# A change to a kernel

A Trainium2 kernel in raw Bass for eight cores. Each change is traced through the code before it is run; then its result is given, and at the end why.

## The inputs

From the reference program:

~~~python
kernel_name = 'mk_adaln_d1_jaxref_2048_691d61'
~~~

The reference program's inputs, by name, type and shape, before any split over the cores:

~~~text
L0_attn_x: float32 [4, 2048, 2048]
L0_attn_Wq: float32 [2048, 2048]
L0_attn_Wk: float32 [2048, 2048]
L0_attn_Wv: float32 [2048, 2048]
L0_attn_Wg: float32 [2048, 48]
L0_attn_Wo: float32 [2048, 2048]
L0_ffn_w_gating: float32 [2, 2048, 8192]
L0_ffn_w_linear: float32 [8192, 2048]
L0_c: float32 [4, 2048]
L0_wmod: float32 [2048, 12288]
~~~

## The kernel

This version passes the check below. Parts that the changes do not touch are left out, as marked.

~~~python
import numpy as np
import ml_dtypes
import concourse.bass as bass
import concourse.mybir as mybir
from concourse.bass_utils import run_bass_kernel_spmd
F32 = mybir.dt.float32
BF16 = mybir.dt.bfloat16
U8 = mybir.dt.uint8
ALU = mybir.AluOpType
AF = mybir.ActivationFunctionType
AX = mybir.AxisListType
BF = ml_dtypes.bfloat16
H, HD, D, NT, OT = 16, 128, 2048, 2048, 1024
NDC = 16
NHC = 64
KAPPA = float(HD) ** -0.5
INVIS = -2097152.0
THR_MIN = -1048576.0
CUR = 4194304.0
KEEP = 2.0 ** 127
EPS = 1e-5
def _cmp_row(b):
    return 32 * (b // 8) + 16 + b % 8
def _blocks(s):
    own = [2 * j + s for j in range(8)]
    oth = [2 * j for j in range(8)] if s == 1 else [15] + [2 * j - 1 for j in range(1, 8)]
    return own, oth
def _perm_ids(s):
    own, oth = _blocks(s)
    return np.concatenate([np.arange(b * 128, b * 128 + 128) for b in own + oth])
def _consts_for_parity(s):
# ... lines 32 to 37 left out
    c["cosk"] = np.tile(ck, (2, 1)).astype(BF)
# ... lines 39 to 56 left out
    Z = np.zeros((128, 128), np.float32)
# ... lines 58 to 62 left out
MOD_ORDER = [x for dc in range(16) for x in (16 + dc, dc)] + list(range(32, 96))
def _stage(ins):
    x = np.asarray(ins["L0_attn_x"], dtype=np.float32)
    def f32(n):
        return np.asarray(ins[n], np.float32)
# ... lines 68 to 107 left out
SLOTS = _slots()
NSL = len(SLOTS)
LAST_OF_G = {max(i for i, s in enumerate(SLOTS) if s[0] == g): g for g in range(2)}
BAND = {5 * g + k: [(jl, a, 8 * a + jl) for jl, a in b]
        for g in range(2) for k, b in enumerate([[(0, 0)], [(0, 1)], [(1, 0), (3, 0)],
                                                 [(1, 1), (3, 1)], [(2, 0), (2, 1)]])}
BSEQ = {p: k for k, p in enumerate(sorted(BAND))}
TRI_SEQ = {p: k for k, p in enumerate(p for p in sorted(BAND) if BAND[p][0][1] == 0)}
PV_AT = {4: [("W", 0), ("W", 1), ("W", 2), ("W", 3)], 5: [("W", 4), ("D", 0), ("D", 1)],
         6: [("D", 2), ("D", 3)], 7: [("D", 4)],
         9: [("W", 5), ("W", 6)], 10: [("W", 7), ("W", 8), ("W", 9)],
         11: [("D", 5), ("D", 6)], 12: [("D", 7), ("D", 8)], 13: [("D", 9), ("D", 10)],
         14: [("D", 11), ("D", 12)], 15: [("D", 13)], 16: [("D", 14)], 17: [("D", 15)],
         18: [("D", 16)], 19: [("D", 17)]}
G_END = {0: 7, 1: 19}
PV_FIRST = {3: [("W", 0), ("W", 1)], 4: [("W", 2), ("W", 3)], 5: [("W", 4)],
            7: [("D", 0), ("D", 1)], 8: [("D", 2), ("D", 3), ("D", 4)],
            10: [("W", 5), ("W", 6)], 11: [("W", 7), ("W", 8), ("W", 9)],
            12: [("D", 5), ("D", 6)], 13: [("D", 7), ("D", 8)], 14: [("D", 9), ("D", 10)],
            15: [("D", 11), ("D", 12)], 16: [("D", 13), ("D", 14)], 17: [("D", 15)],
            18: [("D", 16)], 19: [("D", 17)]}
G_END_FIRST = {0: 8, 1: 19}
MASK_AT = {}
for _p in range(NSL):
    MASK_AT.setdefault((2, 3, 4, 4, 5, 6, 7, 8)[_p] if _p < 8 else _p, []).append(_p)
MASK_FIRST = {5: [0], 6: [1, 2], 7: [3, 4], 8: [5, 6, 7, 8]}
MASK_FIRST.update({p: [p] for p in range(9, NSL)})
NP, NM = 8, 8
N_MM = {"Q": 16, "K": 16, "V": 64}
COST = {"Q": 1.0, "K": 1.0, "V": 0.26}
LATE_V = [("V", H - 1, 1), ("V", H - 1, 3)]
LATE_SLOTS = 5
def _long_tiles(h):
    n = h + 1
    if n == H:
        return LATE_V
    qk = [("Q", n, 0), ("Q", n, 1), ("K", n, 0), ("K", n, 1), ("K", n, 2), ("K", n, 3)]
    if n == H - 1:
        return qk + [("V", n, 0), ("V", n, 2)]
    return qk + [("V", n, 0), ("V", n, 1), ("V", n, 2), ("V", n, 3)]
def _small_at(h):
    n = h + 1
    at = {1 if h < H - 1 else LATE_SLOTS + 1: [("VC", h, 0)], 11: [("OT", h, 0)]}
    if h < 12:
        at[6 if h else 8] = [("MG", h, 0)]
        at[9 if h else 12] = [("MG", h, 1)]
    if h == 0:
        at[3] = [("T", 0, 0), ("T", 0, 1)]
    if h >= 1:
        at[5] = [("OT", h - 1, 1)]
    if n < H:
        at[14] = [("SC", n, 0)]
        at[17] = [("T", n, 0), ("T", n, 1)]
    return at
MG_OF = [("MG", c * 24 // 64 // 2, c * 24 // 64 % 2) for c in range(64)]
MG_BLOCKS = {t: [c for c in range(64) if MG_OF[c] == t] for t in MG_OF}
def _pace(h):
    tiles = _long_tiles(h)
    slow = 2 if h == H - 2 else 1
    costs = [COST[t[0]] * (slow if t[0] == "V" else 1) for t in tiles for _ in range(N_MM[t[0]])]
    ends = [int(x) for x in np.cumsum([N_MM[t[0]] for t in tiles])]
    total = sum(costs)
    nsl = NSL if h < H - 1 else LATE_SLOTS
    counts, done_at, i, acc = [], {}, 0, 0.0
    for p in range(NSL):
        n0 = i
        while i < len(costs) and (acc < total * (p + 1) / nsl - 1e-6 or p >= nsl - 1):
            acc += costs[i]
            i += 1
        counts.append(i - n0)
        done_at[p] = [t for t, en in zip(tiles, ends) if n0 < en <= i]
    return counts, done_at
PACE = [_pace(h) for h in range(H)]
SMALL = [_small_at(h) for h in range(H)]
def _tiles_at(h, p):
    small = SMALL[h].get(p, [])
    return ([t for t in small if t[0] == "T"] + PACE[h][1][p] +
            [t for t in small if t[0] != "T"])
START_TILES = [("Q", 0, 0), ("Q", 0, 1), ("K", 0, 0), ("K", 0, 1), ("K", 0, 2), ("K", 0, 3),
               ("V", 0, 0), ("V", 0, 1), ("GT", 0, 0), ("V", 0, 2), ("V", 0, 3),
               ("SC", 0, 0)]
PE_ORDER = list(START_TILES)
for _h in range(H):
    for _p in range(NSL):
        PE_ORDER.append(("S", _h, _p))
        PE_ORDER += _tiles_at(_h, _p)
PE_ORDER.append(("OT", H - 1, 1))
F_TILES = [t for t in PE_ORDER if t[0] != "S"]
F_NO = {t: i for i, t in enumerate(F_TILES)}
ACT_KINDS = ("Q", "K", "V", "VC", "OT", "T", "GT", "SC")
DVE_KINDS = ("MG", "SC")
ACT_NO, DVE_NO = {}, {}
for _t in F_TILES:
    if _t[0] in ACT_KINDS:
        ACT_NO[_t] = len(ACT_NO) + 1
    if _t[0] in DVE_KINDS:
        DVE_NO[_t] = len(DVE_NO) + 1
START_BANK = {("K", 0, 0): 0, ("K", 0, 1): 1, ("K", 0, 2): 2, ("K", 0, 3): 3,
              ("Q", 0, 0): 4, ("Q", 0, 1): 5}
F_BANK, F_BEFORE = {}, {}
_kf, _ks, _held = 0, 0, {}
for _t in PE_ORDER:
    if _t in START_BANK:
        F_BANK[_t] = START_BANK[_t]
    elif _t[0] in ("Q", "K", "V"):
        F_BANK[_t] = 6 + _kf % 2
        _kf += 1
    else:
        F_BANK[_t] = 4 + _ks % 2
        _ks += 1
    F_BEFORE[_t] = _held.get(F_BANK[_t])
    _held[F_BANK[_t]] = _t
def _rope_pos(h):
    return {7: [0], 10: [1], 13: [2]} if h < H - 1 else {}
WO_EARLY, WO_FROM = 6, 12
WO_COUNT = [0 if p < WO_FROM else WO_EARLY * 16 * (p - WO_FROM + 1) // (NSL - WO_FROM)
            - WO_EARLY * 16 * (p - WO_FROM) // (NSL - WO_FROM) for p in range(NSL)]
_cum = [sum(WO_COUNT[:p + 1]) for p in range(NSL)]
WO_DONE = {p: [u for u in range(WO_EARLY) if (_cum[p - 1] if p else 0) < 16 * (u + 1) <= _cum[p]]
           for p in range(NSL)}
_ot = F_BANK[("OT", H - 1, 1)]
WO_BANK = [6 + u % 2 if u < 8 else (9 - _ot, _ot, 6, 7)[u % 4] for u in range(32)]
WO_PRIOR = [max([v for v in range(u) if WO_BANK[v] == WO_BANK[u]], default=None) for u in range(32)]
STAT_AT = {}
_v = 0
for _u in range(8, 32):
    STAT_AT[_u] = []
    for _ in range(2):
        if _v <= _u - 2:
            STAT_AT[_u].append(_v)
            _v += 1
STAT_AT[32] = list(range(_v, 32))
UP_ORDER = [(hc, hf) for hf in range(2) for hc in range(4)] + \
           [(hc, hf) for hc in range(4, NHC) for hf in range(2)]
UP_NO = {u: k for k, u in enumerate(UP_ORDER)}
MOD_SLOT = [i % 8 for i in range(32)] + [(0, 1, 8, 9)[i % 4] for i in range(64)]
MOD_AFTER = {3: 0, 6: 1, 9: 2, 12: 3, 15: 4}
MOD_VAL, MOD_PRIOR = [], []
_cnt, _lastin = {}, {}
for _i, _s in enumerate(MOD_SLOT):
    _cnt[_s] = _cnt.get(_s, 0) + 16
    MOD_VAL.append(_cnt[_s])
    MOD_PRIOR.append(_lastin.get(_s))
    _lastin[_s] = _i
def build_nc():
    nc = bass.Bass("TRN2", target_bir_lowering=False)
    def din(name, shape, dt=F32):
        return nc.dram_tensor(name, list(shape), dt, kind="ExternalInput").ap()
    xtok = din("xtok", (NT, D))
    xoT = din("xoT", (128, NDC, OT))
    wqkv = din("wqkv", (H, 128, 3, NDC, 128))
    wo = din("wo", (NDC, 128, NDC, 128))
    wg = din("wg", (128, NDC, 48))
    wu = din("wu", (NHC, 128, 2, NDC, 128))
    wl = din("wl", (NDC, 128, NHC, 128))
    wmod = din("wmod", (96, 128, NDC, 128))
    cT = din("cT", (128, 16))
    cos_c = din("cosk", (128, NT), BF16)
    sin_c = din("sink", (128, NT), BF16)
    ident_c = din("ident", (128, 128), BF16)
    am_c = din("ameans", (128, 256), BF16)
    cmpadd_c = din("cmpadd", (128, 256), BF16)
# ... lines 270 to 272 left out
    outT = nc.dram_tensor("outT", [D, OT], F32, kind="ExternalOutput").ap()
    x2_dr = nc.dram_tensor("x2_dr", [128, NDC, OT], F32, kind="Internal").ap()
# ... lines 275 to 293 left out
    init_rdy = sem("init_rdy")
    f_full, f_evA, f_evV = sem("f_full"), sem("f_evA"), sem("f_evV")
    s_full, p_rdy, p_used = sem("s_full"), sem("p_rdy"), sem("p_used")
    pw_rdy, pw_used, tri_k = sem("pw_rdy"), sem("pw_used"), sem("tri_k")
# ... lines 298 to 300 left out
    pc_rdy, rank_k, tin_rdy = sem("pc_rdy"), sem("rank_k"), sem("tin_rdy")
    wo_ps, x2_rdy, x2b_rdy, sq_rdy, sq_free = (
        sem("wo_ps"), sem("x2_rdy"), sem("x2b_rdy"), sem("sq_rdy"), sem("sq_free"))
    mod2_k, mod2_rdy, var_k, var_rdy, ln2_a, rstd_rdy, mr_rdy = (
        sem("mod2_k"), sem("mod2_rdy"), sem("var_k"), sem("var_rdy"), sem("ln2_a"),
        sem("rstd_rdy"), sem("mr_rdy"))
    t1_k, t2_rdy, h2_rdy = sem("t1_k"), sem("t2_rdy"), sem("h2_rdy")
    up_ps, gel_rdy, act_rdy = sem("up_ps"), sem("gel_rdy"), sem("act_rdy")
    dn_ps, wl_used, res_rdy = sem("dn_ps"), sem("wl_used"), sem("res_rdy")
    AMAX = 210688
    arena = nc.alloc_sbuf_tensor("ARENA", [128, AMAX], U8)
    PS = nc.alloc_psum_tensor("PS", [128, 8, 512], F32)
    def V_(off, shape, dt):
        per = int(np.prod(shape[1:])) * mybir.dt.size(dt)
        assert off % 32 == 0 and off + per <= AMAX, (off, per)
        ap = arena[0:shape[0], off:off + per].bitcast(dt)
        if len(shape) > 2:
            names = [f"d{i}" for i in range(1, len(shape))]
            ap = ap.rearrange("p (" + " ".join(names) + ") -> p " + " ".join(names),
                              **{n: shape[i + 1] for i, n in enumerate(names)})
        return ap
    A, B, C, DD = 0, 65536, 131072, 163840
# ... lines 323 to 360 left out
    PW = V_(SC0 + 10496, [128, 4, 2, 128], BF16)
    SM = SC0 + 12800
# ... lines 363 to 375 left out
    XN_OFF = [B + 12288, B + 16384, B + 20480, B + 57472]
    xn = [V_(o, [128, D], BF16) for o in XN_OFF]
    WM_OFF = [DD + 16384 + 4096 * i for i in range(4)] + [B + 45184, B + 28672, B + 49280, B + 53376]
    WM_OFF += [C + 12288, C + 28672]
    wm_sb = [V_(o, [128, NDC, 128], BF16) for o in WM_OFF]
    WO_OFF = [DD + 16384, DD + 20480, A, A + 4096] + [A + 4096 * dc for dc in range(4, NDC)]
# ... lines 382 to 395 left out
    WL_OFF = [DD + 8192 * i for i in range(4)] + [C + 8192 * i for i in range(4)]
    wl_sb = [V_(o, [128, 32, 128], BF16) for o in WL_OFF]
    x2r = V_(SC0, [128, 2, OT], F32)
    def act_at(hc):
        return act_lo[:, hc, :] if hc < 32 else act_hi[:, hc - 32, :]
    def bank(b):
        return PS[:, b, :]
    OALL = PS[:, 0:4, :]
    NF = len(F_TILES)
    def sync_program(e):
        e.dma_start(out=csb, in_=cT).then_inc(c0_ld, 16)
        e.dma_start(out=ident, in_=ident_c).then_inc(c0_ld, 16)
        def load_x(t):
            if t >= 4:
                e.wait_ge(xn_rdy, t - 3)
            e.dma_start(out=x_sb[:, t % 4, :], in_=xtok[t * 128:(t + 1) * 128, :]
                        ).then_inc(x_ld[t % 4], 16)
# ... lines 413 to 418 left out
        def load_xo(dc):
            e.dma_start(out=x2[:, dc, :], in_=xoT[:, dc, :]).then_inc(xo_ld[dc], 16)
        def swap(p):
            h, i = p // 3, p % 3
            second = ("Q", h, 1) if i == 0 else ("K", h, 2 * i - 1)
            e.wait_ge(f_evA, ACT_NO[second])
            if p >= 2:
                e.wait_ge(rope_done, p - 1)
            e.dma_start(out=swp[0:64, p % 2, :], in_=raw[64:128, p % 2, :]
                        ).then_inc(sw_ld[p % 2], 16)
            e.dma_start(out=swp[64:128, p % 2, :], in_=raw[0:64, p % 2, :]
                        ).then_inc(sw_ld[p % 2], 16)
        for h in range(H):
            if h == H - 1:
                e.wait_ge(f_full, F_NO[("V", H - 2, 3)] + 1)
                for dc in range(3):
                    load_xo(dc)
            for i in range(3):
                swap(3 * h + i)
        e.wait_ge(f_full, F_NO[("V", H - 1, 3)] + 1)
        for dc in range(3, 6):
            load_xo(dc)
# ... lines 441 to 444 left out
        load_xo(8)
        e.wait_ge(f_full, NF)
        for dc in range(9, NDC):
            load_xo(dc)
        for u in range(32):
            hf, dc = u // 16, u % 16
            e.wait_ge(x2_rdy, u + 1)
            e.dma_start(out=x2_dr[:, dc, hf * 512:(hf + 1) * 512],
                        in_=x2[:, dc, hf * 512:(hf + 1) * 512]).then_inc(x2_st, 16)
        e.wait_ge(x2_st, 32 * 16)
        e.wait_ge(h2_rdy, 32)
        outv = outT.rearrange("(c p) t -> p c t", p=128)
        def load_x2r(dc):
            if dc >= 2:
                e.wait_ge(out_st[dc % 2], 16 * (dc // 2))
            e.dma_start(out=x2r[:, dc % 2, :], in_=x2_dr[:, dc, :]).then_inc(x2r_ld[dc % 2], 16)
        load_x2r(0)
        load_x2r(1)
        for dc in range(NDC):
            e.wait_ge(res_rdy, 2 * dc + 2)
            e.dma_start(out=outv[:, dc, :], in_=x2r[:, dc % 2, :]).then_inc(out_st[dc % 2], 16)
            if dc + 2 < NDC:
                load_x2r(dc + 2)
        e.wait_ge(out_st[0], 16 * 8)
        e.wait_ge(out_st[1], 16 * 8)
    def gpsimd_program(e):
        def load_mod(c):
            if c >= 36:
                e.wait_ge(f_full, F_NO[MG_OF[c - 36]] + 1)
            elif MOD_PRIOR[c] is not None:
                e.wait_ge(gm_done, MOD_PRIOR[c] + 1)
            e.dma_start(out=wm_sb[MOD_SLOT[c]], in_=wmod[c]).then_inc(wm_ld[MOD_SLOT[c]], 16)
        def load_qkv(h):
            for part in range(3):
                e.dma_start(out=wqkv_sb[:, h % 2, part], in_=wqkv[h, :, part]
                            ).then_inc(w_ld[h % 2][part], 16)
        for c in range(8):
            load_mod(c)
        load_qkv(0)
        e.dma_start(out=wg_sb, in_=wg).then_inc(wg_ld, 16)
        for c in range(8, 32):
            load_mod(c)
        e.wait_ge(xt_full, 64)
        e.wait_ge(rope_done, 2)
        load_qkv(1)
        for c in MG_BLOCKS[("MG", 0, 0)] + MG_BLOCKS[("MG", 0, 1)]:
            load_mod(32 + c)
        for h in range(H):
            if h + 2 < H:
                e.wait_ge(f_full, F_NO[("V", h, 3)] + 1)
                e.wait_ge(rope_done, 3 * h + 6)
                load_qkv(h + 2)
            for c in MG_BLOCKS.get(("MG", h + 1, 0), []) + MG_BLOCKS.get(("MG", h + 1, 1), []):
                load_mod(32 + c)
        def load_wo(dc):
            e.dma_start(out=wo_sb[dc], in_=wo[dc]).then_inc(wo_ld[dc], 16)
        e.wait_ge(f_full, F_NO[MG_OF[63]] + 1)
        for dc in range(2):
            load_wo(dc)
        e.wait_ge(f_full, F_NO[("V", H - 1, 3)] + 1)
        for dc in range(2, NDC):
            load_wo(dc)
        def load_up(hc):
            e.dma_start(out=wu_sb[:, hc % 4], in_=wu[hc]).then_inc(wu_ld[hc % 4], 16)
        e.wait_ge(rope_done, 3 * H)
        load_up(0)
        e.wait_ge(f_full, NF)
        load_up(1)
        e.wait_ge(wo_ps, 18)
        load_up(2)
        load_up(3)
        def load_down(u):
            dc, part = u // 2, u % 2
            e.dma_start(out=wl_sb[u % 8], in_=wl[dc, :, part * 32:(part + 1) * 32, :]
                        ).then_inc(wl_ld[u % 8], 16)
        for hc in range(4, NHC):
            e.wait_ge(up_ps, UP_NO[(hc - 4, 1)] + 1)
            load_up(hc)
        for u in range(4):
            e.wait_ge(up_ps, UP_NO[(60 + u, 1)] + 1)
            load_down(u)
        for u in range(4, 32):
            if u >= 8 and u % 2 == 0:
                e.wait_ge(wl_used, (u - 8) // 2 + 1)
            elif u >= 8:
                e.wait_ge(dn_ps, u - 7)
            load_down(u)
    def tensor_program(e):
        def bank_free(t):
            b = F_BEFORE[t]
            if b is not None and b[0] == "S":
                e.wait_ge(p_rdy, b[1] * NSL + b[2] + 1)
            if b in ACT_NO:
                e.wait_ge(f_evA, ACT_NO[b])
            if b in DVE_NO:
                e.wait_ge(f_evV, DVE_NO[b])
        def proj_tile(t):
            kind, n, i = t
            bank_free(t)
            part = 0 if kind == "Q" else 1
            e.wait_ge(w_ld[n % 2][part], 16 * (n // 2 + 1))
            for dc in range(NDC):
                mm = e.matmul(bank(F_BANK[t]), wqkv_sb[:, n % 2, part, dc, :],
                              hT[:, dc, i * 512:(i + 1) * 512],
                              start=(dc == 0), stop=(dc == NDC - 1))
                if dc == NDC - 1:
                    mm.then_inc(f_full, 1)
                yield mm
        def v_tile(t):
            _, n, i = t
            bank_free(t)
            e.wait_ge(w_ld[n % 2][2], 16 * (n // 2 + 1))
            for k in range(4):
                c = 4 * i + k
                for dc in range(NDC):
                    mm = e.matmul(bank(F_BANK[t])[:, k * 128:(k + 1) * 128],
                                  hT[:, dc, c * 128:(c + 1) * 128],
                                  wqkv_sb[:, n % 2, 2, dc, :],
                                  start=(dc == 0), stop=(dc == NDC - 1))
                    if k == 3 and dc == NDC - 1:
                        mm.then_inc(f_full, 1)
                    yield mm
        def vc_tile(t):
            h = t[1]
            bank_free(t)
            e.wait_ge(f_evA, ACT_NO[("V", h, 3)])
            for c in range(16):
                mm = e.matmul(bank(F_BANK[t])[:, 0:128], am[:, 118 - _cmp_row(2 * c):246 - _cmp_row(2 * c)],
                              V_sb[:, h % 2, c, 0:128], start=(c == 0), stop=(c == 15))
                if c == 15:
                    mm.then_inc(f_full, 1)
                yield mm
        def ot_tile(t):
            _, h, g = t
            bank_free(t)
            for jl in range(4):
                e.wait_ge(cmb, 8 * h + 4 * g + jl + 1)
                mm = e.matmul(bank(F_BANK[t])[:, jl * 128:(jl + 1) * 128],
                              o_sb[:, g, jl, :], ident, start=True, stop=True)
                if jl == 3:
                    mm.then_inc(f_full, 1)
                yield mm
        def sc_tile(t):
            n = t[1]
            bank_free(t)
            e.wait_ge(kc_rdy, 2 * n + 2)
            for j in range(8):
                yield e.matmul(bank(F_BANK[t])[:, j * 32:(j + 1) * 32],
                               Q_sb[:, n % 2, j * 128:(j + 1) * 128], kcmp[:, n % 2, :],
                               start=(j == 0), stop=False)
            yield e.matmul(bank(F_BANK[t])[:, 0:256], ident, cmpadd,
                           start=False, stop=True).then_inc(f_full, 1)
        def t_tile(t):
            _, n, i = t
            bank_free(t)
            e.wait_ge(tin_rdy, 3 * n + 3)
            for k in range(4):
                mm = e.matmul(bank(F_BANK[t])[:, k * 128:(k + 1) * 128],
                              Tin[:, 4 * i + k, :], ident, start=True, stop=True)
                if k == 3:
                    mm.then_inc(f_full, 1)
                yield mm
        def mg_tile(t):
            bank_free(t)
            blocks = MG_BLOCKS[t]
            for k, c in enumerate(blocks):
                e.wait_ge(wm_ld[MOD_SLOT[32 + c]], MOD_VAL[32 + c])
                for dc in range(NDC):
                    mm = e.matmul(bank(F_BANK[t])[:, k:k + 1], wm_sb[MOD_SLOT[32 + c]][:, dc, :],
                                  silu[:, dc:dc + 1], start=(dc == 0), stop=(dc == NDC - 1))
                    if k == len(blocks) - 1 and dc == NDC - 1:
                        mm.then_inc(f_full, 1)
                    yield mm
        def wo_tile(u):
# ... lines 619 to 632 left out
            for ec in range(NDC):
                mm = e.matmul(bank(WO_BANK[u]), wo_sb[dc][:, ec, :], oT[:, hf, ec, :],
                              start=(ec == 0), stop=(ec == NDC - 1))
                if ec == NDC - 1:
                    mm.then_inc(wo_ps, 1)
                yield mm
        TILE = {"Q": proj_tile, "K": proj_tile, "V": v_tile, "VC": vc_tile, "OT": ot_tile,
                "SC": sc_tile, "T": t_tile, "MG": mg_tile}
        def xt_tile(t):
            e.wait_ge(xn_rdy, t + 1)
            for i in range(4):
                b = 4 * t + i
                if b >= 6 and b % 2 == 0:
                    e.wait_ge(xt_evA, (b - 6) // 2 + 1)
                elif b >= 6:
# ... lines 648 to 654 left out
        def gemv(dc):
            if dc >= 2:
                e.wait_ge(mod_ev, 2 * (dc - 1))
            for a in range(2):
                c = 2 * dc + a
                e.wait_ge(wm_ld[MOD_SLOT[c]], MOD_VAL[c])
                for kc in range(NDC):
                    mm = e.matmul(bank(6 + dc % 2)[:, a:a + 1], wm_sb[MOD_SLOT[c]][:, kc, :],
                                  silu[:, kc:kc + 1], start=(kc == 0), stop=(kc == NDC - 1))
                mm.then_inc(gm_done, 1)
# ... lines 665 to 673 left out
        for dc in range(NDC):
# ... lines 675 to 680 left out
            for t in START_TILES[0:6]:
# ... lines 682 to 685 left out
                if dc == NDC - 1:
                    mm.then_inc(f_full, 1)
        e.wait_ge(mod_ev, 32)
        for t in START_TILES[6:]:
            if t[0] == "GT":
                bank_free(t)
                e.wait_ge(wg_ld, 16)
                for j in range(8):
                    for dc in range(NDC):
                        mm = e.matmul(bank(F_BANK[t])[:, j * 48:(j + 1) * 48],
                                      hT[:, dc, j * 128:(j + 1) * 128], wg_sb[:, dc, :],
                                      start=(dc == 0), stop=(dc == NDC - 1))
                mm.then_inc(f_full, 1)
            elif t[0] == "V":
                for _ in v_tile(t):
                    pass
            elif t[0] == "SC":
                e.wait_ge(c1_ld, 16 * 7)
                for _ in sc_tile(t):
                    pass
        def scores(h, p):
            g, segs = SLOTS[p]
            if p == 0:
                e.wait_ge(rope_done, 3 * h + 3)
            bank_free(("S", h, p))
            sb = bank(F_BANK[("S", h, p)])
            for n, (c, q0, wd, c0) in enumerate(segs):
                qs = slice(g * 512 + q0, g * 512 + q0 + wd)
                mm = e.matmul(sb[:, c0:c0 + wd], K_sb[:, h % 2, c * 128:(c + 1) * 128],
                              Q_sb[:, h % 2, qs], start=(n == 0), stop=(n == len(segs) - 1))
            mm.then_inc(s_full, 1)
        def pv_band(h, p):
# ... lines 718 to 720 left out
            if p == 0:
                e.wait_ge(f_evA, ACT_NO[("V", h, 3 if h < H - 1 else 2)])
                if h == 0:
                    e.wait_ge(init_rdy, 9)
            elif g == 1 and h == H - 1:
                e.wait_ge(f_evA, ACT_NO[("V", h, 3)])
            for jl, a, c in BAND[p]:
                if a == 0 and grp >= 1:
                    e.wait_ge(cmb, 4 * (grp - 1) + jl + 1)
                mm = e.matmul(bank(jl)[:, 129:258], PW[:, jl, a, :],
                              V_sb[:, h % 2, c + 4 * g, 0:129], start=(a == 0), stop=False)
            mm.then_inc(pw_used, 1)
        def pv(h, p):
# ... lines 734 to 736 left out
            P = P_sb[gs % NP]
# ... lines 738 to 749 left out
        def values(h, p):
            for kind, q in (PV_AT if h else PV_FIRST).get(p, ()):
                if kind == "W":
                    pv_band(h, q)
                else:
                    pv(h, q)
        def fillers(h):
            for t in _long_tiles(h):
                for mm in TILE[t[0]](t):
                    yield mm
            if h == H - 1:
                for u in range(WO_EARLY):
                    for mm in wo_tile(u):
                        yield mm
        for h in range(H):
            stream = fillers(h)
            for p in range(NSL):
                scores(h, p)
                if h >= 1:
                    values(h - 1, NSL + p)
                values(h, p)
                small = SMALL[h].get(p, ())
                for t in small:
                    if t[0] == "T":
                        for _ in t_tile(t):
                            pass
                for _ in range(PACE[h][0][p] + (WO_COUNT[p] if h == H - 1 else 0)):
                    next(stream)
                for t in small:
                    if t[0] != "T":
                        for _ in TILE[t[0]](t):
                            pass
            for _ in stream:
                pass
        for p in range(NSL, NSL + 2):
            values(H - 1, p)
        for u in range(WO_EARLY, 8):
            for _ in wo_tile(u):
                pass
        for _ in ot_tile(("OT", H - 1, 1)):
            pass
        def stats(u):
            hf, dc = u // 16, u % 16
            e.wait_ge(x2b_rdy, u + 1)
            e.matmul(bank(hf), ones, x2b[:, u % 2, :], start=(dc == 0), stop=(dc == 15))
            e.wait_ge(sq_rdy, u + 1)
            e.matmul(bank(2 + hf), ones, sqr[:, u % 2, :], start=(dc == 0), stop=(dc == 15)
                     ).then_inc(sq_free, 1)
        for u in range(8, 32):
            for _ in wo_tile(u):
                pass
            for v in STAT_AT[u]:
                stats(v)
        for v in STAT_AT[32]:
            stats(v)
        for k, (hc, hf) in enumerate(UP_ORDER):
            e.wait_ge(wu_ld[hc % 4], 16 * (hc // 4 + 1))
            if k == 0:
                e.wait_ge(x2_rdy, 32)
                e.wait_ge(h2_rdy, 16)
            if k == 2:
                e.wait_ge(var_rdy, 2)
            if k == 4:
                e.wait_ge(h2_rdy, 32)
            if k >= 4:
                e.wait_ge(act_rdy, k - 3)
            for proj in range(2):
                for dc in range(NDC):
                    mm = e.matmul(bank(2 * ((k + 2) % 4) + proj), wu_sb[:, hc % 4, proj, dc, :],
                                  h2[:, hf, dc, :], start=(dc == 0), stop=(dc == NDC - 1))
            mm.then_inc(up_ps, 1)
        for u in range(32):
            dc, part = u // 2, u % 2
            e.wait_ge(wl_ld[u % 8], 16 * (u // 8 + 1))
            if u == 0:
                e.wait_ge(act_rdy, 125)
            if u == 1:
                e.wait_ge(act_rdy, 128)
            for hf in range(2):
                if part == 0 and dc >= 4:
                    e.wait_ge(res_rdy, 2 * (dc - 4) + hf + 1)
                for hl in range(32):
                    mm = e.matmul(bank((2 * dc + hf + 4) % 8), wl_sb[u % 8][:, hl, :],
                                  act_at(part * 32 + hl)[:, hf * 512:(hf + 1) * 512],
                                  start=(part == 0 and hl == 0), stop=(part == 1 and hl == 31))
                if part == 1:
                    mm.then_inc(dn_ps, 1)
                elif hf == 1:
                    mm.then_inc(wl_used, 1)
    def scalar_program(e):
        e.wait_ge(c0_ld, 32)
        e.activation(silu1, csb, AF.Exp, scale=-1.0).then_inc(silu_e, 1)
        def xt_out(t):
            for i in (0, 2):
                b = 4 * t + i
                e.wait_ge(xt_full, b + 1)
                e.activation(hT[:, 4 * i:4 * i + 4, t * 128:(t + 1) * 128],
                             bank(b % 6).rearrange("p (c n) -> p c n", c=4), AF.Copy
                             ).then_inc(xt_evA, 1)
        e.wait_ge(init_rdy, 9)
        for t in range(NDC):
            e.wait_ge(st_rdy, t + 1)
            e.activation(rstd1[:, t:t + 1], mv[:, t, 1:2], AF.Ln, bias=epsv).then_inc(act_ln, 1)
            e.wait_ge(act_ln, t + 1)
            e.activation(rstd1[:, t:t + 1], rstd1[:, t:t + 1], AF.Exp, scale=-0.5
                         ).then_inc(rs_rdy, 1)
            e.wait_ge(nm_rdy, t + 1)
            if t >= 4:
                e.wait_ge(xt_full, 4 * (t - 3))
            e.activation(xn[t % 4], x_sb[:, t % 4, :], AF.Identity, bias=nmr[:, t:t + 1],
                         scale=rstd1[:, t:t + 1]).then_inc(xn_rdy, 1)
            if t >= 1:
                xt_out(t - 1)
        xt_out(15)
        def drain(t):
            kind, n, i = t
            src = bank(F_BANK[t])
            e.wait_ge(f_full, F_NO[t] + 1)
            if kind == "VC":
                e.activation(vcmp[:, n % 2, :], src[:, 0:128], AF.Copy).then_inc(f_evA, 1)
# ... lines 870 to 878 left out
            elif kind == "OT":
                e.activation(oT[:, i, n, :], src, AF.Copy).then_inc(f_evA, 1)
            elif kind == "SC":
                if n >= 1:
                    e.wait_ge(tin_rdy, 3 * n)
# ... lines 884 to 891 left out
        def cmp_out(h, g):
            grp = 2 * h + g
            e.wait_ge(o_done, 4 * grp + 4)
            if grp >= 1:
                e.wait_ge(cmb, 4 * grp)
            e.activation(t_sb, OALL[:, :, 258:386], AF.Copy).then_inc(cmp_rdy, 1)
        for t in START_TILES:
            if t[0] in ACT_KINDS:
                drain(t)
        for h in range(H):
            for p in range(NSL):
                gs = h * NSL + p
                e.wait_ge(s_full, gs + 1)
                if gs >= NP:
                    e.wait_ge(p_used, gs - NP + 1)
                e.activation(P_sb[gs % NP], bank(F_BANK[("S", h, p)]), AF.Exp, scale=KAPPA
                             ).then_inc(p_rdy, 1)
                if p == G_END[1] - NSL and h >= 1:
                    cmp_out(h - 1, 1)
                if p == (G_END if h else G_END_FIRST)[0]:
                    cmp_out(h, 0)
                for t in _tiles_at(h, p):
                    if t[0] in ACT_KINDS:
                        drain(t)
        cmp_out(H - 1, 1)
        drain(("OT", H - 1, 1))
        def apply2(k):
            hf, dc = k // 16, k % 16
            e.wait_ge(t2_rdy, k + 1)
            e.activation(h2[:, hf, dc, :], t2[:, k % 2, :], AF.Identity,
                         bias=modv[:, 48 + dc:49 + dc], scale=onepc[:, 16 + dc:17 + dc]
                         ).then_inc(h2_rdy, 1)
        def rstd2(hf):
            e.wait_ge(var_rdy, hf + 1)
            e.activation(varr, varr, AF.Ln, bias=epsv).then_inc(ln2_a, 1)
            e.wait_ge(ln2_a, hf + 1)
            e.activation(rstdr, varr, AF.Exp, scale=-0.5).then_inc(rstd_rdy, 1)
        e.wait_ge(mod2_rdy, 3)
        e.wait_ge(cmb, 8 * H)
        for u in range(32):
            hf, dc = u // 16, u % 16
            e.wait_ge(x2_rdy, u + 1)
            if u >= 2:
                e.wait_ge(sq_free, u - 1)
            e.activation(x2b[:, u % 2, :], x2[:, dc, hf * 512:(hf + 1) * 512], AF.Copy
                         ).then_inc(x2b_rdy, 1)
            e.activation(sqr[:, u % 2, :], x2[:, dc, hf * 512:(hf + 1) * 512], AF.Square
                         ).then_inc(sq_rdy, 1)
            if u == 18:
                rstd2(0)
            if 19 <= u < 27:
                apply2(2 * (u - 19))
                apply2(2 * (u - 19) + 1)
        rstd2(1)
        for k in range(16, 32):
            apply2(k)
        for k in range(128):
            e.wait_ge(up_ps, k + 1)
            if k >= 2:
                e.wait_ge(act_rdy, k - 1)
            e.activation(gel[:, k % 2, :], bank(2 * ((k + 2) % 4)), AF.Gelu_apprx_tanh
                         ).then_inc(gel_rdy, 1)
    def vector_program(e):
        e.memset(epsv, EPS).then_inc(init_rdy, 1)
        e.memset(ones, 1.0).then_inc(init_rdy, 1)
        e.memset(V_sb[:, :, :, 128:130], 1.0).then_inc(init_rdy, 1)
        e.memset(Tin, 0.0).then_inc(init_rdy, 1)
        e.memset(tsc, 1.0).then_inc(init_rdy, 1)
        e.wait_ge(init_rdy, 5)
        for q in range(4):
            e.memset(tsc[32 * q:32 * q + 16], KEEP).then_inc(init_rdy, 1)
        lnk = 0
        e.wait_ge(silu_e, 1)
        e.tensor_scalar(silu1, silu1, 1.0, None, ALU.add).then_inc(dve_ln, 1)
        e.wait_ge(dve_ln, 1)
        e.reciprocal(silu1, silu1).then_inc(dve_ln, 1)
        e.wait_ge(dve_ln, 2)
        e.tensor_tensor(silu, silu1, csb, ALU.mult).then_inc(silu_rdy, 1)
        lnk = 2
        def stats1(t):
            nonlocal lnk
            e.wait_ge(x_ld[t % 4], 16 * (t // 4 + 1))
            for q in range(4):
                e.bn_stats(out=bnst[:, t % 4, q, :], in_=x_sb[:, t % 4, q * 512:(q + 1) * 512]
                           ).then_inc(dve_ln, 1)
                lnk += 1
            e.wait_ge(dve_ln, lnk)
            e.bn_aggr(out=mv[:, t, :], in_=bnst[:, t % 4]).then_inc(st_rdy, 1)
        def xt_out(t):
            for i in (1, 3):
                b = 4 * t + i
                e.wait_ge(xt_full, b + 1)
                e.tensor_copy(hT[:, 4 * i:4 * i + 4, t * 128:(t + 1) * 128],
                              bank(b % 6).rearrange("p (c n) -> p c n", c=4)
                              ).then_inc(xt_evV, 1)
        def mod_evac(dc):
            e.wait_ge(gm_done, 2 * dc + 2)
            e.tensor_scalar(onepc[:, dc:dc + 1], bank(6 + dc % 2)[:, 0:1], 1.0, None, ALU.add
                            ).then_inc(mod_ev, 1)
            e.tensor_copy(modv[:, dc:dc + 1], bank(6 + dc % 2)[:, 1:2]).then_inc(mod_ev, 1)
        stats1(0)
        for t in range(NDC):
            e.wait_ge(rs_rdy, t + 1)
            e.scalar_tensor_tensor(nmr[:, t:t + 1], mv[:, t, 0:1], -1.0, rstd1[:, t:t + 1],
                                   ALU.mult, ALU.mult).then_inc(nm_rdy, 1)
            if t < 15:
                stats1(t + 1)
            if t >= 1:
                xt_out(t - 1)
                if t - 1 in MOD_AFTER:
# ... lines 1002 to 1006 left out
        for dc in range(NDC):
# ... lines 1008 to 1031 left out
        def top8(t):
# ... lines 1033 to 1046 left out
            if n >= 1:
                e.wait_ge(f_full, F_NO[("T", n - 1, 1)] + 1)
            T4 = Tin.rearrange("p j (q r) -> p j q r", q=4)
            for a in range(2):
# ... lines 1051 to 1065 left out
        def drain(t):
            kind, n, i = t
            e.wait_ge(f_full, F_NO[t] + 1)
            if kind == "MG":
                blocks = MG_BLOCKS[t]
                e.tensor_copy(modv[:, 32 + blocks[0]:33 + blocks[-1]],
                              bank(F_BANK[t])[:, 0:len(blocks)]).then_inc(f_evV, 1)
            elif kind == "SC":
                top8(t)
        ck = 0
        def combine(h, g):
# ... lines 1077 to 1083 left out
            if h >= 1:
                e.wait_ge(f_full, F_NO[("OT", h - 1, g)] + 1)
            for jl in range(4):
                e.scalar_tensor_tensor(t_sb[:, jl, :], bank(jl)[:, 0:128], cof[:, jl, 0:1],
# ... lines 1088 to 1100 left out
        e.wait_ge(gate_rdy, 1)
        drain(("SC", 0, 0))
        mk = 0
        def clamp(c0):
            nonlocal mk
            sl = modv[:, c0:c0 + 16]
            e.tensor_scalar(clsc[:, 0:16], sl, 0.0, 2.0, ALU.is_ge, ALU.mult).then_inc(mod2_k, 1)
            e.wait_ge(mod2_k, mk + 1)
            e.tensor_scalar(clsc[:, 16:32], clsc[:, 0:16], 1.0, None, ALU.subtract
                            ).then_inc(mod2_k, 1)
            e.wait_ge(mod2_k, mk + 2)
            e.tensor_tensor(clsc[:, 0:16], sl, clsc[:, 16:32], ALU.mult).then_inc(mod2_k, 1)
            e.wait_ge(mod2_k, mk + 3)
            e.tensor_scalar(clsc[:, 32:48], clsc[:, 0:16], 0.25, None, ALU.max
                            ).then_inc(mod2_k, 1)
            e.wait_ge(mod2_k, mk + 4)
            mk += 4
            e.tensor_tensor(sl, clsc[:, 16:32], clsc[:, 32:48], ALU.mult).then_inc(mod2_rdy, 1)
        def heads(P, p):
            k = p % 5
            if k < 2:
                return P[:, 0:128]
            return P.rearrange("p (s n) -> p s n", n=128)[:, 0:(3 if k == 4 else 4):(2 if k == 4 else 3), :]
        def twice(tab):
            return tab.unsqueeze(1).broadcast_to([128, 2, 128])
        def band(h, p):
            k, gs = p % 5, h * NSL + p
            P = P_sb[gs % NP]
# ... lines 1129 to 1142 left out
                e.tensor_tensor(heads(P, p), heads(P, p), twice(tri), ALU.min).then_inc(tri_k, 1)
            elif k == 3:
                e.tensor_tensor(PW[:, 1:4:2, 1, :], heads(P, p), twice(oth), ALU.min
                                ).then_inc(pw_rdy, 1)
            else:
                e.tensor_tensor(PW[:, 2, :, :], heads(P, p),
                                swam[:, 1, 0:256].rearrange("p (s n) -> p s n", s=2), ALU.min
                                ).then_inc(pw_rdy, 1)
                e.wait_ge(pw_rdy, nb + 1)
                e.tensor_tensor(P[:, 0:128], P[:, 0:128], tri, ALU.min).then_inc(tri_k, 1)
        m_count = 0
        m_of = {}
        def spread(h, p):
            nonlocal m_count
            g, segs = SLOTS[p]
            gs = h * NSL + p
            e.wait_ge(f_evA, ACT_NO[("T", h, g)])
            if gs >= NM:
                e.wait_ge(pm_rdy, gs - NM + 1)
            for (c, q0, wd, c0) in segs:
                q = g * 512 + q0
                e.stream_shuffle(M_32[:, gs % NM, c0 // 2:(c0 + wd) // 2],
                                 T_32[:, h % 2, q // 2:(q + wd) // 2], [c] * 32
                                 ).then_inc(m_rdy, 1)
                m_count += 1
            m_of[gs] = m_count
        def select(h, p):
            gs = h * NSL + p
            P = P_sb[gs % NP]
            e.wait_ge(m_rdy, m_of[gs])
            if p in TRI_SEQ:
                e.wait_ge(tri_k, 6 * h + TRI_SEQ[p] + 1)
            elif p in BAND:
                e.wait_ge(pw_rdy, 10 * h + BSEQ[p] + 1)
            else:
                e.wait_ge(p_rdy, gs + 1)
            e.tensor_tensor(P, P, M_sb[:, gs % NM, :], ALU.min).then_inc(pm_rdy, 1)
        def residual(u):
            hf, dc = u // 16, u % 16
            if hf == 0:
                e.wait_ge(xo_ld[dc], 16)
            e.wait_ge(wo_ps, u + 1)
            x2u = x2[:, dc, hf * 512:(hf + 1) * 512]
            e.scalar_tensor_tensor(x2u, bank(WO_BANK[u]), modv[:, 32 + dc:33 + dc], x2u,
                                   ALU.mult, ALU.add).then_inc(x2_rdy, 1)
        for h in range(H):
            ropes = _rope_pos(h)
            if h == H - 1:
                e.wait_ge(f_evV, DVE_NO[MG_OF[63]])
                clamp(32)
                clamp(80)
                e.tensor_scalar(onepc[:, 16:32], modv[:, 64:80], 1.0, None, ALU.add
                                ).then_inc(mod2_rdy, 1)
                e.wait_ge(mod2_rdy, 3)
            for p in range(NSL):
                gs = h * NSL + p
                if p in BAND:
                    band(h, p)
                at = MASK_AT if h else MASK_FIRST
                for q in at.get(p, ()):
                    select(h, q)
                for q in at.get(p + 1, ()):
                    spread(h, q)
                if p == G_END[1] - NSL and h >= 1:
                    combine(h - 1, 1)
                if p == (G_END if h else G_END_FIRST)[0]:
                    combine(h, 0)
                for t in _tiles_at(h, p):
                    if t[0] in DVE_KINDS:
                        drain(t)
                for i in ropes.get(p, ()):
                    rope(h + 1, i)
                if h == H - 1:
                    for u in WO_DONE[p]:
                        residual(u)
        combine(H - 1, 1)
        vk = 0
        def norm2(hf):
            nonlocal vk
            e.wait_ge(sq_free, 16 * hf + 16)
            if hf == 1:
                e.wait_ge(t2_rdy, 16)
            e.tensor_scalar(mrr, bank(hf), 1.0 / D, None, ALU.mult).then_inc(var_k, 1)
            e.wait_ge(var_k, vk + 1)
            e.tensor_tensor(rstdr, mrr, mrr, ALU.mult).then_inc(var_k, 1)
            e.wait_ge(var_k, vk + 2)
            vk += 2
            e.scalar_tensor_tensor(varr, bank(2 + hf), 1.0 / D, rstdr, ALU.mult, ALU.subtract
                                   ).then_inc(var_rdy, 1)
        def norm2b(hf):
            e.wait_ge(rstd_rdy, hf + 1)
            e.tensor_tensor(mrr, mrr, rstdr, ALU.mult).then_inc(mr_rdy, 1)
            e.wait_ge(mr_rdy, hf + 1)
        def apply2(k):
            hf, dc = k // 16, k % 16
            if k >= 2:
                e.wait_ge(h2_rdy, k - 1)
            e.tensor_tensor(t2[:, k % 2, :], x2[:, dc, hf * 512:(hf + 1) * 512], rstdr, ALU.mult
                            ).then_inc(t1_k, 1)
            e.wait_ge(t1_k, k + 1)
            e.tensor_tensor(t2[:, k % 2, :], t2[:, k % 2, :], mrr, ALU.subtract
                            ).then_inc(t2_rdy, 1)
        for u in range(WO_EARLY, 32):
            residual(u)
            if u == 17:
                e.wait_ge(x2_rdy, 16)
                norm2(0)
            if u == 18:
                norm2b(0)
            if 19 <= u < 27:
                apply2(2 * (u - 19))
                apply2(2 * (u - 19) + 1)
        e.wait_ge(x2_rdy, 32)
        norm2(1)
        norm2b(1)
        for k in range(16, 32):
            apply2(k)
        for k, (hc, hf) in enumerate(UP_ORDER):
            if hc == 32 and hf == 0:
                e.wait_ge(x2_st, 32 * 16)
            e.wait_ge(gel_rdy, k + 1)
            e.tensor_tensor(act_at(hc)[:, hf * 512:(hf + 1) * 512], gel[:, k % 2, :],
                            bank(2 * ((k + 2) % 4) + 1), ALU.mult).then_inc(act_rdy, 1)
        for dc in range(NDC):
            e.wait_ge(x2r_ld[dc % 2], 16 * (dc // 2 + 1))
            for hf in range(2):
                e.wait_ge(dn_ps, 2 * dc + hf + 1)
                e.scalar_tensor_tensor(x2r[:, dc % 2, hf * 512:(hf + 1) * 512],
                                       bank((2 * dc + hf + 4) % 8), modv[:, 80 + dc:81 + dc],
                                       x2r[:, dc % 2, hf * 512:(hf + 1) * 512],
                                       ALU.mult, ALU.add).then_inc(res_rdy, 1)
    with nc.Block() as blk:
        @blk.sync
        def _(eng):
            sync_program(eng)
        @blk.gpsimd
        def _(eng):
            gpsimd_program(eng)
        @blk.tensor
        def _(eng):
            tensor_program(eng)
        @blk.vector
        def _(eng):
            vector_program(eng)
        @blk.scalar
        def _(eng):
            scalar_program(eng)
    return nc
def kernel(**inputs):
    maps = _stage(inputs)
    nc = build_nc()
    res = run_bass_kernel_spmd(nc, maps, core_ids=list(range(8)))
    out = np.zeros((4, NT, D), np.float32)
    for core in range(8):
        b, s = core // 2, core % 2
        own = _perm_ids(s)[0:OT]
        oTv = np.asarray(res.results[core]["outT"])
        out[b, own] = oTv.T
    return out
~~~

## The check

Each version is built for the chip and then run in the instruction-level simulator with its race detector on. The run must end, and the outputs must be finite and agree with the reference within bounds. A version can fail by a data race, a semaphore race, a deadlock, NaN or inf, wrong values, a read of memory that it has not written, or a refusal by the build. The simulator fills memory that was never written with NaN and refuses most reads of bytes that still belong to an earlier tile. The race detector takes semaphore waits and drains, with what follows from them, as order. Queue order serves between TensorE's matmuls and transposes, except in the row-tile case below; on another engine it does not order a compute instruction's write after an earlier compute instruction's read, whatever the distance. It also counts as data races, when nothing orders them, two engines on one PSUM bank and 32-partition quadrant, reads included; two matmuls from different row tiles of one tiling mode into one bank and quadrant; and two Pool instructions in which different Q7 cores both read or both write the same 16 partitions, the cores being counted from each operand's start partition. A wait on an engine's compute instruction covers its earlier compute instructions. Most reads of SBUF or PSUM bytes last written under another tensor's name are refused, padding included.

## Change 1, to the kernel above

~~~diff
--- before.py
+++ after.py
@@ -156,7 +156,7 @@
     if h >= 1:
         at[5] = [("OT", h - 1, 1)]
     if n < H:
-        at[14] = [("SC", n, 0)]
+        at[14 if n < H - 1 else 15] = [("SC", n, 0)]
         at[17] = [("T", n, 0), ("T", n, 1)]
     return at
 MG_OF = [("MG", c * 24 // 64 // 2, c * 24 // 64 % 2) for c in range(64)]
@@ -219,6 +219,8 @@
     _held[F_BANK[_t]] = _t
 def _rope_pos(h):
     return {7: [0], 10: [1], 13: [2]} if h < H - 1 else {}
+CLAMP_STAGE = 12
+UP_EARLY = 20
 WO_EARLY, WO_FROM = 6, 12
 WO_COUNT = [0 if p < WO_FROM else WO_EARLY * 16 * (p - WO_FROM + 1) // (NSL - WO_FROM)
             - WO_EARLY * 16 * (p - WO_FROM) // (NSL - WO_FROM) for p in range(NSL)]
@@ -493,9 +495,10 @@
             if h + 2 < H:
                 e.wait_ge(f_full, F_NO[("V", h, 3)] + 1)
                 e.wait_ge(rope_done, 3 * h + 6)
-                load_qkv(h + 2)
             for c in MG_BLOCKS.get(("MG", h + 1, 0), []) + MG_BLOCKS.get(("MG", h + 1, 1), []):
                 load_mod(32 + c)
+            if h + 2 < H:
+                load_qkv(h + 2)
         def load_wo(dc):
             e.dma_start(out=wo_sb[dc], in_=wo[dc]).then_inc(wo_ld[dc], 16)
         e.wait_ge(f_full, F_NO[MG_OF[63]] + 1)
@@ -508,7 +511,7 @@
             e.dma_start(out=wu_sb[:, hc % 4], in_=wu[hc]).then_inc(wu_ld[hc % 4], 16)
         e.wait_ge(rope_done, 3 * H)
         load_up(0)
-        e.wait_ge(f_full, NF)
+        e.wait_ge(wo_ps, 14)
         load_up(1)
         e.wait_ge(wo_ps, 18)
         load_up(2)
@@ -809,12 +812,12 @@
                 e.wait_ge(h2_rdy, 16)
             if k == 2:
                 e.wait_ge(var_rdy, 2)
-            if k == 4:
-                e.wait_ge(h2_rdy, 32)
             if k >= 4:
                 e.wait_ge(act_rdy, k - 3)
             for proj in range(2):
                 for dc in range(NDC):
+                    if k == 4 and proj == 0:
+                        e.wait_ge(h2_rdy, 17 + dc)
                     mm = e.matmul(bank(2 * ((k + 2) % 4) + proj), wu_sb[:, hc % 4, proj, dc, :],
                                   h2[:, hf, dc, :], start=(dc == 0), stop=(dc == NDC - 1))
             mm.then_inc(up_ps, 1)
@@ -943,14 +946,18 @@
                 apply2(2 * (u - 19))
                 apply2(2 * (u - 19) + 1)
         rstd2(1)
-        for k in range(16, 32):
-            apply2(k)
-        for k in range(128):
+        def gelu(k):
             e.wait_ge(up_ps, k + 1)
             if k >= 2:
                 e.wait_ge(act_rdy, k - 1)
             e.activation(gel[:, k % 2, :], bank(2 * ((k + 2) % 4)), AF.Gelu_apprx_tanh
                          ).then_inc(gel_rdy, 1)
+        for k in range(16, 32):
+            apply2(k)
+            if k == UP_EARLY:
+                gelu(0)
+        for k in range(1, 128):
+            gelu(k)
     def vector_program(e):
         e.memset(epsv, EPS).then_inc(init_rdy, 1)
         e.memset(ones, 1.0).then_inc(init_rdy, 1)
@@ -1187,7 +1194,7 @@
                                    ALU.mult, ALU.add).then_inc(x2_rdy, 1)
         for h in range(H):
             ropes = _rope_pos(h)
-            if h == H - 1:
+            if h == CLAMP_STAGE:
                 e.wait_ge(f_evV, DVE_NO[MG_OF[63]])
                 clamp(32)
                 clamp(80)
@@ -1255,14 +1262,19 @@
         e.wait_ge(x2_rdy, 32)
         norm2(1)
         norm2b(1)
-        for k in range(16, 32):
-            apply2(k)
-        for k, (hc, hf) in enumerate(UP_ORDER):
+        def up_out(k):
+            hc, hf = UP_ORDER[k]
             if hc == 32 and hf == 0:
                 e.wait_ge(x2_st, 32 * 16)
             e.wait_ge(gel_rdy, k + 1)
             e.tensor_tensor(act_at(hc)[:, hf * 512:(hf + 1) * 512], gel[:, k % 2, :],
                             bank(2 * ((k + 2) % 4) + 1), ALU.mult).then_inc(act_rdy, 1)
+        for k in range(16, 32):
+            apply2(k)
+            if k == UP_EARLY + 2:
+                up_out(0)
+        for k in range(1, 128):
+            up_out(k)
         for dc in range(NDC):
             e.wait_ge(x2r_ld[dc % 2], 16 * (dc // 2 + 1))
             for hf in range(2):
~~~

### Trace

1. The hunks, in order.
 - `_small_at`: ("SC", 15, 0) moves from slot 14 to slot 15 of stage h = 14; this touches PE_ORDER and banks 4/5.
 - Constants: `CLAMP_STAGE = 12`, `UP_EARLY = 20`.
 - `gpsimd_program`, loop over h: `load_qkv(h + 2)` moves behind the `load_mod` loop; its two waits stay in front. Semaphores w_ld, wm_ld, f_full; buffers wqkv_sb, wm_sb.
 - `load_up(1)` waits on wo_ps 14 instead of f_full NF; buffer wu_sb slot 1.
 - Tensor, k = 4: `h2_rdy` 32 becomes 17 + dc per matmul.
 - Scalar: `gelu(0)` is issued after `apply2(20)`; the rest stay in order.
 - Vector: the clamps move from stage 15 to stage 12.
 - Vector: `up_out(0)` is issued after `apply2(22)`.

2. SC at slot 15. The last slot is 17, since `range(NSL, NSL + 2)` must reach key 19 of PV_AT, so NSL is 18. For h = 14 the keys are 1 (or LATE_SLOTS + 1 only at h = 15), 5, 11, 15 and 17, with no collision. The ring on banks 4/5 was S14, SC, S15, S16, S17, and becomes S14, S15, SC, S16, S17; the same number of tiles passes, so later banks keep their parity. S17 takes SC's bank and `bank_free` waits on both f_evA and f_evV for SC. T at slot 17 waits `tin_rdy, 3 * n + 3` = 48, made by top8, which DVE reaches in slot 15, needing only SC's f_full and what it needed before. All four queues use `_tiles_at`, so numbering agrees. The bodies of top8 and the scalar SC drain are left out. On the printed lines nothing here blocks.

3. GpSimd order. The old lines issued `load_qkv(h + 2)` directly after `e.wait_ge(rope_done, 3 * h + 6)`. Now the mod loads for stage h + 1 come first:
 `for c in MG_BLOCKS.get(("MG", h + 1, 0), []) + MG_BLOCKS.get(("MG", h + 1, 1), []): load_mod(32 + c)`.
 Inside `load_mod`: `if c >= 36: e.wait_ge(f_full, F_NO[MG_OF[c - 36]] + 1)`. Suspicion: can one of these waits name a filler tile of stage h + 1 itself, which would hold the weights that stage needs?

4. First trip, h = 0. MG_OF[c] comes from c * 24 // 64. For c = 5 this is 120 // 64 = 1; c = 6 gives 144 // 64 = 2; c = 7 gives 168 // 64 = 2; c = 8 gives 192 // 64 = 3; c = 9 gives 3; c = 10 gives 240 // 64 = 3; c = 11 gives 4. So ("MG", 1, 0) owns blocks 6, 7 and ("MG", 1, 1) owns blocks 8, 9, 10.
 The loads and their waits are:
 - load_mod(38): MG_OF[2], value 0, ("MG", 0, 0).
 - load_mod(39): MG_OF[3], 72 // 64 = 1, ("MG", 0, 1).
 - load_mod(40): MG_OF[4], 96 // 64 = 1, ("MG", 0, 1).
 - load_mod(41): MG_OF[5], 1, ("MG", 0, 1).
 - load_mod(42): MG_OF[6], 2, ("MG", 1, 0).
 The first four wait on stage-0 tiles, at slots 8 and 12 (`at[6 if h else 8]`, `at[9 if h else 12]`). The fifth waits on ("MG", 1, 0), which `_small_at(1)` puts at slot 6 of stage 1. GpSimd executes its own program in order, so `load_qkv(2)`, now behind load_mod(42), is not issued until the tensor engine has finished stage 1 slot 6.

5. What the tensor engine needs before that slot. Stage h = 1 streams `_long_tiles(1)`, n = 2: ("Q", 2, 0) first. PACE: total = 6 * 16 * 1.0 + 4 * 64 * 0.26 = 162.56; divided by 18 this is 9.03, so slot 0 takes 10 matmuls. `for _ in range(PACE[h][0][p] ...): next(stream)` therefore enters `proj_tile(("Q", 2, 0))` in slot 0, which does `e.wait_ge(w_ld[n % 2][part], 16 * (n // 2 + 1))`, that is w_ld[0][0] >= 32.

6. Who increments w_ld[0][0]? Only `load_qkv` with even h: `load_qkv(0)` gives 16, and the next is `load_qkv(2)`, giving 32. `load_qkv(1)` feeds w_ld[1]. The remaining call sites are the one in the loop and the two before it, so no other instruction supplies the missing 16.

7. Closing the ring: the tensor engine stands in stage 1, slot 0, at w_ld[0][0] >= 32; that needs `load_qkv(2)`; GpSimd stands before it at load_mod(42), which needs f_full >= F_NO[("MG", 1, 0)] + 1; f_full is incremented only by tensor matmuls, in PE order, and ("MG", 1, 0) lies at slot 6 behind slot 0. Could f_full reach that count otherwise? Each filler tile adds 1, and F_NO numbers them in the same order, with ("Q", 2, 0) itself earlier in the list. It cannot. Stage 0 itself uses `load_qkv(1)`, issued before the loop, so the run reaches this point. Neither side has another way out, whatever the timing. This is a deadlock on every schedule.

8. Remaining places, briefly. The clamps at stage 12 wait f_evV for MG_OF[63]; 63 * 24 // 64 = 23, ("MG", 11, 1), drained by DVE in stage 11 slot 9, ahead of stage 12 on the same queue. clamp(32) and clamp(80) rewrite modv columns no MG drain writes later. No stall.

9. `load_up(1)` on wo_ps 14: the offset of wu_sb and what lies under its slot 1 are in left-out lines, so this stays open. It comes long after stage 1.

10. At k = 4 the tensor engine runs (0, 1), hf = 1, so `h2[:, 1, dc]` is apply2 index 16 + dc, count 17 + dc: exact. proj 1 follows the dc = 15 wait of 32.

11. The early gelu: `gelu(0)` needs up_ps 1, which rests on h2_rdy 16 and wu_ld[0]. DVE `apply2(22)` waits h2_rdy 21, met by scalar apply2 0 to 20, all before `gelu(0)`. `up_out(0)` then waits gel_rdy 1. No cycle; where gel and act_lo lie in SBUF is left out. These lines are never reached.

12. Weighing. The GpSimd reordering yields a circular wait at stage 1, slot 0, certain from printed numbers and earlier than any other changed instruction that could misbehave. The open overlay questions in steps 9 and 11 rank below it. The forecast is that the run stops with the tensor queue waiting on w_ld[0][0] and GpSimd on f_full.

Verdict before the run: it deadlocks (chance of passing: 2 in 100).

### Result

The version deadlocked.

~~~text
DeadlockException: Deadlock detected!
simulate(): machine quiescent with 5 timeline(s) still parked — deadlock:
  Core 0: PE waits for PL, PL waits for PE.
  Core 0: PE is stuck at I-3014 (EventSemaphore, just before kernel.py:550): w_ld0_0 (Sem117) is 16 and must be >= 32. PL I-513 (DMACopy, kernel.py:481) would add 16, but comes 2 instructions after I-511, where PL is stuck; 6 more instructions would add to it.
  Core 0: PL is stuck at I-511 (EventSemaphore, just before kernel.py:478): f_full (Sem191) is 31 and must be >= 38. PE I-3042 (Matmult, kernel.py:550) would add 1, but comes 28 instructions after I-3014, where PE is stuck; 249 more instructions would add to it.
  Core 0: ACT is stuck at I-24914 (EventSemaphore, just before kernel.py:910): s_full (Sem194) is 19 and must be >= 20. PE I-3026 (Matmult, kernel.py:717) would add 1, but comes 12 instructions after I-3014, where PE is stuck; 268 more instructions would add to it.
  Core 0: SP is stuck at I-105 (EventSemaphore, just before kernel.py:429): f_evA (Sem192) is 29 and must be >= 32. ACT I-24922 (Activation, kernel.py:880) would add 1, but comes 8 instructions after I-24914, where ACT is stuck; 227 more instructions would add to it.
  Core 0: DVE is stuck at I-20527 (EventSemaphore, just before kernel.py:1145): p_rdy (Sem195) is 19 and must be >= 20. ACT I-24916 (Activation, kernel.py:910) would add 1, but comes 2 instructions after I-24914, where ACT is stuck; 268 more instructions would add to it.
~~~

## Trying a fix

Steps 4 to 7 already found it: PE at w_ld0_0, 16 against 32, needs load_qkv(2), PL's I-513; PL at I-511 needs f_full 38, from ("MG", 1, 0), while it is 31. Only mod loads whose wait names a stage-h tile may precede load_qkv.

~~~diff
--- before.py
+++ after.py
@@ -496,8 +496,12 @@
                 e.wait_ge(f_full, F_NO[("V", h, 3)] + 1)
                 e.wait_ge(rope_done, 3 * h + 6)
-            for c in MG_BLOCKS.get(("MG", h + 1, 0), []) + MG_BLOCKS.get(("MG", h + 1, 1), []):
+            mods = MG_BLOCKS.get(("MG", h + 1, 0), []) + MG_BLOCKS.get(("MG", h + 1, 1), [])
+            early = [c for c in mods if MG_OF[c - 4][1] <= h]
+            for c in early:
                 load_mod(32 + c)
             if h + 2 < H:
                 load_qkv(h + 2)
+            for c in mods[len(early):]:
+                load_mod(32 + c)
         def load_wo(dc):
             e.dma_start(out=wo_sb[dc], in_=wo[dc]).then_inc(wo_ld[dc], 16)
~~~

At h = 0 blocks 6 to 9 go first, behind stage-0 tiles; load_qkv(2) follows, then block 10 waits for ("MG", 1, 0). Later stages split alike, and the mod order, hence MOD_VAL, is kept. wo_ps 14 comes after the last OT tile in PE order, so load_up(1) is no earlier than before. The main risk is the early gelu(0) and up_out(0), since the places of gel and act_lo are left out. Chance of passing: 85 in 100.

The patched version passed the check.

The run confirms that the ring is gone and that the later hunks pass together; none was tested alone, and the patched version was not run on a chip. The patch cures the fault. It adds no new hold: the waits of the early mod loads are met once `rope_done` has reached 3 * h + 6. It gives up one or two blocks a stage, which stay behind `load_qkv`.

## Why change 1 failed

The deciding rule comes from the code: a wait on one queue holds everything behind it, a DMA issue included. Before the change, `load_qkv(h + 2)` was issued straight after its two waits, ahead of every mod load of the next stage. The waits are the program's own, so a chip would hang too (not run); the Trainium skill's page on debugging hangs names unsatisfiable semaphore waits as a cause.

The trace in hindsight. One statement is false: step 2 says that all four queues use `_tiles_at`. Only `scalar_program` and `vector_program` call it, and `PE_ORDER` is built with it; `tensor_program` walks `SMALL` and `PACE` itself, in the same order, so the numbering agrees all the same. Steps 4 to 7 hold, and they decided it. The trace did not compute the f_full count of 38, though the printed tables give it. Step 2 rested partly on left-out `top8` and drain lines, and step 9 left `load_up(1)` open, although the printed PE order puts tile 13 of `wo_tile` after the last OT tile, so wo_ps 14 comes no earlier than f_full NF. What steps 8 to 11 examined stayed in the patched version, which passed; that settles it for the simulator only. The trace named no second fault, and the run showed none.

To carry over. When a DMA issue moves behind other loads on an in-order queue, take every wait in those loads, find the tile it names, and check whether that tile comes after one that needs the moved load.
